# A change to a kernel

A Trainium2 kernel in raw Bass. Each change is traced through the code before it is run; then its result is given, and at the end why.

## The inputs

From the reference program:

~~~python
kernel_name = 'mk_macaron_d4_jaxref_r8_7e680e'
~~~

The reference program's inputs, by name, type and shape:

~~~text
L0_attn_x: float32 [4, 1024, 128]
L0_attn_Wq: float32 [128, 128]
L0_attn_Wk: float32 [128, 128]
L0_attn_Wv: float32 [128, 128]
L0_attn_Wfc: float32 [128, 128]
L0_ffn_router_w: float32 [8, 128]
L0_ffn_w1: float32 [8, 512, 128]
L0_ffn_b1: float32 [8, 512]
L0_ffn_w2: float32 [8, 128, 512]
L0_ffn_b2: float32 [8, 128]
L1_attn_w_qkv: float32 [128, 384]
L1_attn_w_out: float32 [128, 128]
L1_attn_b_out: float32 [128]
L1_ffn_w_gate: int32 [384, 128]
L1_ffn_w_up: int32 [384, 128]
L1_ffn_w_down: int32 [128, 384]
L2_attn_Wq: float32 [128, 128]
L2_attn_bq: float32 [128]
L2_attn_Wk: float32 [128, 128]
L2_attn_bk: float32 [128]
L2_attn_Wv: float32 [128, 128]
L2_attn_bv: float32 [128]
L2_attn_gamma: float32 []
L2_ffn_router_w: float32 [128, 8]
L2_ffn_router_b: float32 [8]
L2_ffn_w1: float32 [8, 128, 512]
L2_ffn_b1: float32 [8, 512]
L2_ffn_w2: float32 [8, 512, 128]
L2_ffn_b2: float32 [8, 128]
L3_attn_time_maa_x: float32 [128]
L3_attn_time_maa_w: float32 [128]
L3_attn_time_maa_k: float32 [128]
L3_attn_time_maa_v: float32 [128]
L3_attn_time_maa_r: float32 [128]
L3_attn_time_maa_g: float32 [128]
L3_attn_time_maa_w1: float32 [128, 160]
L3_attn_time_maa_w2: float32 [5, 32, 128]
L3_attn_time_decay: float32 [128]
L3_attn_time_decay_w1: float32 [128, 64]
L3_attn_time_decay_w2: float32 [64, 128]
L3_attn_time_faaaa: float32 [16, 8]
L3_attn_W_r: float32 [128, 128]
L3_attn_W_k: float32 [128, 128]
L3_attn_W_v: float32 [128, 128]
L3_attn_W_g: float32 [128, 128]
L3_attn_W_o: float32 [128, 128]
L3_attn_ln_gamma: float32 [128]
L3_attn_ln_beta: float32 [128]
L3_ffn_W_r: float32 [128, 128]
L3_ffn_W_k: float32 [128, 128]
L3_ffn_W_v: float32 [128, 128]
L3_ffn_mu_r: float32 [128]
L3_ffn_mu_k: float32 [128]
~~~

## The kernel

This version passes the check below. Parts that the changes do not touch are left out, as marked.

~~~python
from contextlib import ExitStack
import numpy as np
import concourse.bass as bass
import concourse.mybir as mybir
F32 = mybir.dt.float32
BF16 = mybir.dt.bfloat16
I32 = mybir.dt.int32
U32 = mybir.dt.uint32
ALU = mybir.AluOpType
ACT = mybir.ActivationFunctionType
AX = mybir.AxisListType
P = 128
B, S, D = 4, 1024, 128
T = B * S
CH = 512
TPC = CH // P
NCH = T // CH
E = 8
FF = 512
# ... lines 20 to 27 left out
ROWS = E * REGION
# ... lines 29 to 32 left out
def need(eng, sem, count):
    if isinstance(count, int) and count <= 0:
        return
    eng.wait_ge(sem, count)
def bcast(ap, shape):
    return ap.broadcast_to(shape)
def per_token(ap, n):
    return bcast(ap[:].rearrange("p (t a) -> p t a", a=1), [P, TPC, n])
class Chain:
    def __init__(self, eng, sem, start):
        self.eng, self.sem, self.count = eng, sem, start
    def then(self, ins):
        ins.then_inc(self.sem, 1)
        self.count = self.count + 1
    def wait(self):
        need(self.eng, self.sem, self.count)
# ... lines 49 to 66 left out
def open_net(nc, st, ins):
    n = Net()
    n.ins = ins
    def sb(name, shape, dt=F32):
        return st.enter_context(nc.sbuf_tensor(name, shape, dt))
# ... lines 72 to 109 left out
class Norm:
    def __init__(self, nc, st, net, tag, dest, route, across=False, settled=False, joint=False, deep=False):
        self.across, self.settled, self.joint = across, settled, joint
        def sb(name, shape, dt=F32):
            return st.enter_context(nc.sbuf_tensor(f"{tag}_norm_{name}", shape, dt))
# ... lines 115 to 132 left out
        self.xn = sb("xn", [P, XRING, TOPK, TPC, XCOLS] if route else [P, self.depth, CH])
# ... lines 134 to 147 left out
            self.over = sb("over", [P, E, NTT])
# ... lines 149 to 195 left out
    def apply(self, dve, c):
        nc = self.nc
        dve.wait_ge(self.rstd_ready, c + 1)
        if not self.settled:
            need(dve, self.xn_ready, c - self.depth + 1)
        nc.vector.scalar_tensor_tensor(self.small(self.shifts, c), self.small(self.mvs, c)[:, :, 0], -1.0,
                                       self.rstd_at(c), ALU.mult, ALU.mult).then_inc(self.shift_ready, 1)
    def spread(self, act, c):
        nc = self.nc
        act.wait_ge(self.shift_ready, c + 1)
        if self.route:
            need(act, self.turned, c - XRING + 1)
            need(act, self.scattered[c % XRING], 16 * TPC * TOPK * (c // XRING))
        elif not self.settled:
            need(act, self.turned, c - self.depth + 1)
        x, rows = self.view(self.net.x, c), self.turned_rows(c)
        for i in range(TPC):
            ins = nc.scalar.activation(rows[:, i, :], x[:, i, :], ACT.Identity, bias=self.small(self.shifts, c)[:, i:i + 1],
                                       scale=self.rstd_at(c)[:, i:i + 1])
        ins.then_inc(self.xn_ready, 1)
# ... lines 216 to 220 left out
        ins = self.nc.scalar.activation(rows[:, i, :], x[:, i, :], ACT.Identity,
                                        bias=self.small(self.shifts, c)[:, i:i + 1],
                                        scale=self.rstd_at(c)[:, i:i + 1])
        if i == TPC - 1:
            ins.then_inc(self.xn_ready, 1)
    def pick(self, dve, c, bias):
# ... lines 227 to 229 left out
        def first_of(logits, top, found, one):
# ... lines 231 to 334 left out
    def rstd_pow(self, pool, c):
        pool.wait_ge(self.var_ready, c + 1)
        if not self.settled:
            need(pool, self.xn_ready, c - self.depth + 1)
        self.nc.gpsimd.tensor_tensor(self.rstd_at(c), self.ve_at(c), self.net.nhalf[:],
                                     ALU.pow).then_inc(self.rstd_ready, 1)
# ... lines 341 to 365 left out
    def scatter(self, pool, c, tiles=range(TPC)):
        pool.wait_ge(self.placed, c + 1)
        pool.wait_ge(self.doubled, 2 * (c + 1))
        for i in tiles:
            for k in range(TOPK):
                n = self.tile_at(c, i) * TOPK + k
                self.nc.gpsimd.indirect_dma_start(
                    out=self.net.xs_rows, out_offset=bass.IndirectOffsetOnAxis(ap=self.net.pos[:, n:n + 1], axis=0),
                    in_=self.xn[:, c % XRING, k, i, :], in_offset=None).then_inc(self.scattered[c % XRING], 16)
# ... lines 375 to 377 left out
    def turn(self, pe, c):
# ... lines 379 to 381 left out
        xn = self.turned_rows(c)
# ... lines 383 to 414 left out
    def keep(self, act, c, spread=True):
# ... lines 416 to 418 left out
        if self.route:
            need(act, self.logits_ready, c)
            self.nc.scalar.activation(self.xs[:], self.tbank[:], ACT.Copy).then_inc(self.kept, 1)
            rows = self.xn[:, c % XRING]
            self.nc.scalar.activation(rows[:, 1, :, 0:D], rows[:, 0, :, 0:D], ACT.Copy).then_inc(self.doubled, 1)
            self.nc.scalar.activation(rows[:, :, :, D], self.view(self.net.back_row, c, TOPK).rearrange("p t k -> p k t"),
                                      ACT.Copy).then_inc(self.doubled, 1)
        else:
            self.nc.scalar.activation(self.view(self.dest, c), self.tbank[:].rearrange("p (t d) -> p t d", d=D),
                                      ACT.Copy).then_inc(self.kept, 1)
# ... lines 429 to 467 left out
    ins = net.ins
    return [(net.w1, ins[layer + "_w1"]), (net.bs, ins[layer + "_bs"]), (net.w2, ins[layer + "_w2"])]
def load_stage(nc, net, router):
    ins = net.ins
    with Scope(nc) as st:
        norm = Norm(nc, st, net, "ln0", net.xnT[0], True, joint=True)
# ... lines 474 to 478 left out
        first = [(net.ident, ins["ident"]), (net.rconst, ins["rconst"]), (net.L0_rw, ins["L0_rw"]), (net.tri, ins["tri"]),
# ... lines 480 to 514 left out
        def _(act):
            act.wait_ge(first_loaded, 16 * len(first))
# ... lines 517 to 543 left out
        def _(pe):
            pe.wait_ge(first_loaded, 16 * len(first))
# ... lines 546 to 558 left out
        def _(dve):
            dve.wait_ge(first_loaded, 16 * len(first))
# ... lines 561 to 580 left out
def moe_stage(nc, net, tag, layer, func, dest):
    with Scope(nc) as st:
        norm = Norm(nc, st, net, tag, dest, False) if dest is not None else None
        part = Part(nc, st, tag)
# ... lines 585 to 608 left out
        def _(sp):
            for i in range(SLOTS):
                if i % GROUP == 0:
                    first = slot_values(sp, net.slot_row, i, ROWS - P)
                need(sp, y_kept, i - RING + 1)
                sp.dma_start(xr[:, i % RING, :], net.xs_rows[bass.ds(first[i % GROUP], P), :]).then_inc(loaded[i % RING], 16)
# ... lines 615 to 624 left out
        def _(pe):
# ... lines 626 to 646 left out
            for s in range(SLOTS + 2):
# ... lines 648 to 652 left out
                if i >= 0:
                    if i % GROUP == 0:
                        first = slot_values(pe, net.slot_w, i, (E - 1) * FF)
# ... lines 656 to 659 left out
        def _(act):
            def prepare(i):
                need(act, hid_ready, i - WRING + 1)
                nc.scalar.activation(wr[:, i % WRING, :], w1[:, bass.ds(first[i % GROUP], FF)], ACT.Copy).then_inc(w_kept, 1)
                act.wait_ge(turned, i + 1)
                nc.scalar.activation(xT[:, i % 3, :], tbank[i % 2][:, 0:P], ACT.Copy).then_inc(xT_kept, 1)
            first = slot_values(act, net.slot_w, 0, (E - 1) * FF)
            prepare(0)
            prepare(1)
            for i in range(SLOTS):
                if i + 2 < SLOTS:
                    if (i + 2) % GROUP == 0:
                        first = slot_values(act, net.slot_w, i + 2, (E - 1) * FF)
# ... lines 673 to 688 left out
        def _(dve):
# ... lines 690 to 718 left out
            at = {}
# ... lines 720 to 746 left out
H = 16
HD = D // H
class Part:
    def __init__(self, nc, st, tag):
        self.nc, self.st, self.tag = nc, st, tag
    def sb(self, name, shape, dt=F32):
        return self.st.enter_context(self.nc.sbuf_tensor(f"{self.tag}_{name}", shape, dt))
# ... lines 754 to 758 left out
        part = Part(nc, st, tag + "_in")
        self.norm = Norm(nc, st, net, tag + "_in", dest, False, across=across, deep=bufs > 1)
        self.norm.tbank = bank
# ... lines 762 to 783 left out
def head_mix_stage(nc, net, tag, src, dest, router):
    with Scope(nc) as st:
        norm = Norm(nc, st, net, tag, dest, True)
        front = Returned(nc, st, net, tag, src, net.bank[6], bufs=1)
        part = Part(nc, st, tag)
# ... lines 789 to 793 left out
        top, den, rden = part.sb("top", [P, 2, H]), part.sb("den", [P, 2, H]), part.sb("rden", [P, 2, H])
# ... lines 795 to 799 left out
        qkv_bank, s_bank, m_bank, y_bank = net.bank[0:2], net.bank[2:4], net.bank[4:6], net.bank[6]
# ... lines 801 to 817 left out
        def _(pe):
# ... lines 819 to 825 left out
            def sum_scores(n):
# ... lines 827 to 831 left out
                ins.then_inc(s_ready, 1)
# ... lines 833 to 848 left out
            def project(c):
                pe.wait_ge(mixT_kept, c + 1)
                for i in range(TPC):
                    s = slice(i * P, (i + 1) * P)
                    ins = nc.tensor.matmul(y_bank[:, s], mixT[:, s], net.L0_wfc[:], start=True, stop=True)
                ins.then_inc(y_ready, 1)
# ... lines 855 to 887 left out
        def _(act):
            def keep(n):
                at = D if is_summed(n) else 2 * D
                act.wait_ge(qkv_ready, n + 1)
                need(act, mixed, n - KV + 1)
                nc.scalar.activation(kv[:, n % KV, :], qkv_bank[n % 2][:, at:at + 2 * D], ACT.Copy).then_inc(kv_kept, 1)
# ... lines 894 to 901 left out
            def keep_mix(c):
                need(act, y_ready, c)
                act.wait_ge(mix_turned, c + 1)
                nc.scalar.activation(mixT[:], y_bank[:], ACT.Copy).then_inc(mixT_kept, 1)
# ... lines 906 to 938 left out
        def _(pool):
            def times_values(n):
# ... lines 941 to 946 left out
                nc.gpsimd.tensor_tensor(prod_pv[:, a % 2, :].rearrange("p (t h d) -> p t h d", h=H, d=HD),
                                        bcast(p.rearrange("p t (h z) -> p t h z", z=1), shape),
                                        bcast(v.rearrange("p (t z) d -> p t z d", z=1), shape), ALU.mult).then_inc(pv_done, 1)
# ... lines 950 to 972 left out
        def _(dve):
            STEPS = 3
            chain = Chain(dve, own, 0)
            def times_keys(n):
                dve.wait_ge(kv_kept, n + 1)
                need(dve, s_ready, n - QK + 1)
                at = D if is_summed(n) else 0
                shape = [P, HD, H, H]
                q, k = grid(qkv_bank[n % 2][:, 0:D], H), grid(kv[:, n % KV, at:at + D], H)
                nc.vector.tensor_tensor(prod_qk[:, n % QK, :].rearrange("p (d h t) -> p d h t", h=H, t=H),
                                        bcast(q.rearrange("p d (h z) -> p d h z", z=1), shape),
                                        bcast(k.rearrange("p (d z) t -> p d z t", z=1), shape), ALU.mult).then_inc(qk_done, 1)
            def below_top(n):
                s = grid(s_bank[n % 2][:, 0:HH], H)
                dve.wait_ge(s_ready, n + 1)
                need(dve, logit_ready, n - 1)
                chain.then(nc.vector.tensor_reduce(top[:, n % 2, :], s, AX.X, ALU.max))
                chain.wait()
# ... lines 991 to 993 left out
            def share(n):
                dve.wait_ge(exp_ready, n + 1)
                chain.then(nc.vector.tensor_reduce(den[:, n % 2, :], grid(prob_of(n), H), AX.X, ALU.add))
                chain.wait()
                chain.then(nc.vector.reciprocal(rden[:, n % 2, :], den[:, n % 2, :]))
            def scale(n):
                c, i = divmod(n, TPC)
                need(dve, mix_turned, c - 1)
                chain.wait()
                nc.vector.tensor_tensor(grid(mixed_tiles[:, c % 2, i * P:(i + 1) * P], HD), grid(m_bank[n % 2][:, 0:D], HD),
                                        bcast(grid(rden[:, n % 2, :], 1), [P, H, HD]), ALU.mult).then_inc(mixed, 1)
# ... lines 1005 to 1010 left out
            def sum_values(n):
                chain.wait()
# ... lines 1013 to 1064 left out
def swiglu_stage(nc, net, tag, src, dest, router, preload=(), after_experts=False):
    with Scope(nc) as st:
        norm = Norm(nc, st, net, tag, dest, router is not None, joint=router is not None)
        router = router or Router()
        part = Part(nc, st, tag)
# ... lines 1070 to 1186 left out
        def _(dve):
# ... lines 1188 to 1197 left out
            def body(c, depth):
                before, gates = depth > 0, depth > 1 and norm.route
# ... lines 1200 to 1244 left out
HPB = S // CH
TPB = S // P
# ... lines 1247 to 1251 left out
GROUP_ROWS = P // 2
QRING = 4
HRING = 2 * QRING
LEAD = 2
MROWS = 3
VCOL = 32
HEADS_SUMMED = 3
SUM_COLS = HEADS_SUMMED * (HD + 1)
def slot(t, h, start, rows):
    at = (h // 2 % 2) * GROUP_ROWS + start
# ... lines 1262 to 1265 left out
        for at, count, p, step in runs:
# ... lines 1267 to 1269 left out
def rope_stage(nc, net, tag, src, q_parts, k_parts):
    with Scope(nc) as st:
        part = Part(nc, st, tag)
# ... lines 1273 to 1277 left out
        set_up, heads_clear, qk_ready, v_ready, turned = (
            part.sem(k) for k in ("set_up", "heads_clear", "qk_ready", "v_ready", "turned"))
# ... lines 1280 to 1282 left out
        stored = [part.sem(f"parts_stored{hf}") for hf in range(HPB)]
# ... lines 1284 to 1288 left out
        def _(sp):
            def body(c, b, hf):
# ... lines 1291 to 1298 left out
                if c >= HPB - 1 and c - HPB + 1 < HRING - 1:
                    load_head(net, sp, q_parts, k_parts, 0, c - HPB + 1)
            batches(sp, body)
            for hf in range(HPB):
                sp.wait_ge(stored[hf], 16 * 2 * NPART * B)
        @block.tensor
        def _(pe):
            def body(c, b, hf):
# ... lines 1307 to 1314 left out
                ins.then_inc(v_ready, 1)
            batches(pe, body)
        @block.scalar
        def _(act):
            def body(c, b, hf):
                need(act, stored[hf], 16 * 2 * NPART * b)
                for p in range(NPART):
                    for w in "qk":
                        act.wait_ge(part_in[w], c * NPART + p + 1)
                        nc.scalar.activation(split[w][:, hf, p, :], full[w][:, p, :], ACT.Copy).then_inc(part_out[w], 1)
                    if p == 0:
                        if c == 0:
                            act.wait_ge(set_up, 1)
                        act.wait_ge(v_ready, c + 1)
                        v = net.v1[:].rearrange("p t (h e) -> p t h e", e=HD + 1)[:, c * TPC:(c + 1) * TPC, :, 0:HD]
                        nc.scalar.activation(v, net.bank[4][:].rearrange("p (t h d) -> p t h d", h=H, d=HD),
                                             ACT.Copy).then_inc(v_kept, 1)
# ... lines 1332 to 1360 left out
                                            ALU.subtract).then_inc(part_in["q"], 1)
            batches(dve, body)
def attention_stage(nc, net, tag, dest, q_parts, k_parts, router):
    with Scope(nc) as st:
        assert router is None
        norm = Norm(nc, st, net, tag, dest, False)
        part = Part(nc, st, tag)
        RING = 5
        PAIRS = TPB // 2
        AHEAD = H - 2
        NMRING = 3
        SPANS = (3, 3, 3, 3, 2, 2)
# ... lines 1373 to 1379 stand in the diff
        rem = part.sb("m_rem", [P, 2, TPB])
# ... lines 1381 to 1387 stand in the diff
        o = part.sb("o", [P, 2, TPB, D])
        oT = part.sb("oT", [P, S])
# ... lines 1390 to 1398 stand in the diff
        first_of = [sum(SPANS[:g]) for g in range(len(SPANS))]
        def a_bank(n):
            return net.banks[:, 2 * (n % 2):2 * (n % 2) + 2, :]
        def s_bank(n):
            return net.bank[(4, 5, 7)[n % 3]]
        def span(h):
            g = max(g for g in range(len(SPANS)) if first_of[g] <= h)
            return g, h - first_of[g], SPANS[g]
        def opens(h):
            return span(h)[1] == 0
        def closes(h):
            g, at, size = span(h)
            return at == size - 1
        def closed(u):
            if u < 0:
                return 0
            b, h = divmod(u, H)
            return b * len(SPANS) + span(h)[0] + (1 if closes(h) else 0)
        def ahead(b, h):
            if h < H:
                return b, h
            return None if is_last(b, B) else (b + 1, h - H)
        def before(b, h):
            if h > 0:
                return b, h - 1
            return None if is_first(b) else (b - 1, H - 1)
        def chunk(b, hf):
            return b * HPB + hf
        def p_at(b, h, kt):
            return ((b * H + h) * TPB + kt) % RING
        a_place, s_place = {}, {("max", 0, 0): 0}
        for v in range(LEAD):
            for qt in range(TPB):
                a_place["row", *divmod(v, H), qt] = len(a_place)
        for u in range(UNITS):
            b, h = divmod(u, H)
            for kt in range(TPB):
                if u + LEAD < UNITS:
                    a_place["row", *divmod(u + LEAD, H), kt] = len(a_place)
                for hf in range(HPB):
# ... lines 1439 to 1454 stand in the diff
            a_place["y", B - 1, hf] = len(a_place)
        for hf in range(HPB):
            s_place["xn", B - 1, hf] = len(s_place)
        @block.sync
        def _(sp):
            def rows(b, h):
                sp.wait_ge(s_used, s_place["max", b, h] + 1)
                for n in range(MROWS):
                    dst = slot(net.Q, h, KROWS + n, 1).rearrange("r (a t) -> r a t", t=P)
                    sp.dma_start(dst, mparts[n * TPB:(n + 1) * TPB, h % 2, :]).then_inc(m_rows[h % 2], 16)
            def body(b):
                for h in range(H):
                    rows(b, h)
                    fetched = ahead(b, h + HRING - 1)
                    if fetched:
                        last = before(b, h)
                        if last:
                            sp.wait_ge(s_ready, s_place["score", *last, TPB - 1, HPB - 1] + 1)
                        load_head(net, sp, q_parts, k_parts, *fetched)
            sp.dma_start(pv_sel[:], net.ins["pv_sel"]).then_inc(sel_loaded, 16)
# ... lines 1475 to 1479 left out
            for n in range(HRING):
                sp.wait_ge(loaded[n], 16 * NLOADS * B * H // HRING)
            for n in range(2):
                sp.wait_ge(m_rows[n], 16 * MROWS * B * H // 2)
        @block.tensor
        def _(pe):
            def take_a(n):
                need(pe, a_used, n - 1)
                return a_bank(n)
            def take_s(n):
                need(pe, s_used, n - 2)
                return s_bank(n)
            def big(b, h, qt, hf):
                if qt == 0 and hf == 0:
                    pe.wait_ge(loaded[h % HRING], (b * (H // HRING) + h // HRING + 1) * 16 * NLOADS)
                n = a_place["row", b, h, qt]
                out = take_a(n) if hf == 0 else a_bank(n)
                ins = nc.tensor.matmul(out[:, hf, :], slot(net.Q, h, 0, KROWS)[:, qt * P:(qt + 1) * P],
                                       slot(net.K, h, 0, KROWS)[:, hf * CH:(hf + 1) * CH], start=True, stop=True)
                if hf == HPB - 1:
                    ins.then_inc(a_ready, 1)
            def turn(b, h):
                v = b * H + h
                out = take_s(s_place["max", b, h])
                pe.wait_ge(nm_split, v + 1)
                nc.tensor.matmul(out[0:MCOLS, 0:P], mcols[:, v % NMRING].rearrange("p n q -> p (n q)"), ident16[:],
                                 start=True, stop=True).then_inc(s_ready, 1)
            def small(b, h, kt, hf):
                if kt == 0 and hf == 0:
                    pe.wait_ge(m_rows[h % 2], (b * (H // 2) + h // 2 + 1) * 16 * MROWS)
                out = take_s(s_place["score", b, h, kt, hf])
                nc.tensor.matmul(out[:], slot(net.K, h, 0, KROWS + MROWS)[:, kt * P:(kt + 1) * P],
                                 slot(net.Q, h, 0, KROWS + MROWS)[:, hf * CH:(hf + 1) * CH],
                                 start=True, stop=True).then_inc(s_ready, 1)
            def pv(row):
                unit, half = divmod(row, TPB)
                pair, half = divmod(half, 2)
                b, h = divmod(unit, H)
                if pair == 0 and half == 0:
                    pe.wait_ge(v_ready, unit + 1)
                    need(pe, sums_kept, closed(unit - 1))
                if half == 0:
                    pe.wait_ge(s_used, s_place["score", b, h, 2 * pair + 1, HPB - 1] + 1)
                cols = slice(half * CH // 2, (half + 1) * CH // 2)
                for odd in range(2):
                    kt = 2 * pair + odd
                    for hf in range(HPB):
                        at = (odd * HPB + hf) * VCOL
                        q = pT[:, p_at(b, h, kt), hf * CH:(hf + 1) * CH]
                        ins = nc.tensor.matmul(pv_bank[at:at + VCOL, cols], vb[:, h, kt, :], q[:, cols],
                                               start=(opens(h) and pair == 0 and half == 0), stop=(closes(h) and pair == PAIRS - 1),
# ... lines 1531 to 1550 stand in the diff
            def project(b, hf):
                out = take_a(a_place["y", b, hf])
                pe.wait_ge(s_used, s_place["o", b, hf] + 1)
                for i in range(TPC):
                    t = slice(hf * CH + i * P, hf * CH + (i + 1) * P)
                    ins = nc.tensor.matmul(out[:, 0, i * P:(i + 1) * P], oT[:, t], net.L1_wout[:], start=True, stop=True)
                ins.then_inc(a_ready, 1)
            def turn_norm(b, hf):
                out = take_s(s_place["xn", b, hf])
                pe.wait_ge(norm.xn_ready, chunk(b, hf) + 1)
                rows = norm.turned_rows(chunk(b, hf))
                for i in range(TPC):
# ... lines 1563 to 1574 stand in the diff
                        for qt in range(TPB):
                            for hf in range(HPB):
                                big(b, h, qt, hf)
                            if h == 1 and qt == 3:
                                turn(b, 0)
                for h in range(H):
                    fetched, last, turned = ahead(b, h + LEAD), before(b, h), ahead(b, h + 1)
                    for kt in range(TPB):
                        for hf in range(HPB):
                            if fetched:
                                big(*fetched, kt, hf)
                            small(b, h, kt, hf)
                        if kt == TURN_AT and turned:
# ... lines 1588 to 1601 stand in the diff
        def _(act):
            def exp(b, h, kt):
                need(act, pv_step, ((b * H + h) * TPB + kt - RING) // 2 + 1)
                for hf in range(HPB):
                    n = s_place["score", b, h, kt, hf]
                    act.wait_ge(s_ready, n + 1)
                    nc.scalar.activation(pT[:, p_at(b, h, kt), hf * CH:(hf + 1) * CH], s_bank(n), ACT.Exp,
                                         scale=HD ** -0.5).then_inc(s_used, 1)
            def keep_max(b, h):
                n = s_place["max", b, h]
                need(act, m_rows[h % 2], (b * (H // 2) + h // 2) * 16 * MROWS)
                act.wait_ge(s_ready, n + 1)
                nc.scalar.activation(mparts[:, h % 2, :], s_bank(n)[0:MCOLS, 0:P], ACT.Copy).then_inc(s_used, 1)
            def evacuate(b, h):
                done = closed(b * H + h)
# ... lines 1617 to 1624 stand in the diff
                    act.wait_ge(a_ready, a_place["y", b - 1, hf] + 1)
                act.wait_ge(s_ready, n + 1)
                nc.scalar.activation(oT[:, hf * CH:(hf + 1) * CH], s_bank(n), ACT.Copy).then_inc(s_used, 1)
            def keep_norm(b, hf):
                n = s_place["xn", b, hf]
                act.wait_ge(s_ready, n + 1)
                nc.scalar.activation(norm.view(dest, chunk(b, hf)), s_bank(n).rearrange("p (t d) -> p t d", d=D),
                                     ACT.Copy).then_inc(s_used, 1)
            def spread(b, hf, i):
                c = chunk(b, hf)
                if i == 0:
                    act.wait_ge(norm.shift_ready, c + 1)
                    if c > 0:
                        act.wait_ge(s_ready, s_place["xn", *divmod(c - 1, HPB)] + 1)
                rows, x = norm.turned_rows(c), norm.view(net.x, c)
                ins = nc.scalar.activation(rows[:, i, :], x[:, i, :], ACT.Identity, bias=norm.small(norm.shifts, c)[:, i:i + 1],
                                           scale=norm.rstd_at(c)[:, i:i + 1])
# ... lines 1642 to 1653 stand in the diff
                for h in range(H):
                    last, turned = before(b, h), ahead(b, h + 1)
                    for kt in range(TPB):
                        exp(b, h, kt)
                        if kt == TURN_AT and turned:
# ... lines 1659 to 1668 stand in the diff
        @block.gpsimd
        def _(pool):
            def split_max(b, h):
                v = b * H + h
                steps = Chain(pool, split_step, 4 * v)
                parts, left = mcols[:, v % NMRING], nm[:, v % NMRING, :]
                if v >= NMRING:
                    pool.wait_ge(s_ready, s_place["max", *divmod(v - NMRING, H)] + 1)
                pool.wait_ge(a_used, a_place["row", b, h, TPB - 1] + 1)
                for n in range(MROWS - 1):
                    steps.then(nc.gpsimd.tensor_copy(parts[:, n, :], left))
                    steps.wait()
                    steps.then(nc.gpsimd.tensor_tensor(rem[:, n, :], left, parts[:, n, :], ALU.subtract))
# ... lines 1682 to 1696 stand in the diff
                b_out = bcast(net.L1_bout[:].rearrange("p (a d) -> p a d", a=1), [P, TPC, D])
                pool.wait_ge(a_used, a_place["y", b, hf] + 1)
                nc.gpsimd.tensor_tensor(x3, x3, b_out, ALU.add).then_inc(norm.x_whole, 1)
            def body(b):
                if is_first(b):
                    nc.gpsimd.tensor_copy(ident16[:], net.ident[:])
                    nc.gpsimd.memset(vb[:], 0.0).then_inc(v_clear, 1)
                    pool.wait_ge(v_clear, 1)
                    for h in range(LEAD):
                        copy_v(b, h)
                    split_max(b, 0)
                    for h in range(LEAD, AHEAD):
                        copy_v(b, h)
# ... lines 1710 to 1723 stand in the diff
        def _(dve):
            def largest(b, h, qt):
                v, n = b * H + h, a_place["row", b, h, qt]
                if qt == 0:
                    need(dve, nm_split, v - NMRING + 1)
# ... lines 1729 to 1763 stand in the diff
                        for qt in range(TPB):
                            largest(b, h, qt)
                for h in range(H):
                    fetched, last = ahead(b, h + LEAD), before(b, h)
# ... lines 1768 to 1779 stand in the diff
NEXP = 8
PW = 2 * P + 2
DEN_EPS = 1e-6
class Powers:
    def __init__(self, nc, net, part):
        self.nc, self.net = nc, net
        self.gamma = part.sb("gamma", [P, NEXP])
        self.bits, self.nbits = part.sb("bits", [P, NEXP, PW]), part.sb("nbits", [P, NEXP, PW])
        self.causal, self.factor = part.sb("causal", [P, P]), part.sb("factor", [P, PW])
        self.loaded, self.step = part.sem("power_loads"), part.sem("power_step")
    def load(self, sp):
        ins = self.net.ins
        for t, src in ((self.bits[:], ins["bits"]), (self.nbits[:], ins["nbits"]), (self.causal[:], ins["causal"]),
# ... lines 1793 to 1795 left out
    def squares(self, dve):
        step = Chain(dve, self.step, 0)
        dve.wait_ge(self.loaded, 64)
        step.then(self.nc.vector.memset(self.net.power[:], 1.0))
        for k in range(1, NEXP):
            before = self.gamma[:, k - 1:k]
            step.then(self.nc.vector.tensor_tensor(self.gamma[:, k:k + 1], before, before, ALU.mult))
            step.wait()
    def raise_bit(self, dve, k):
        power = self.net.power
        step = Chain(dve, self.step, NEXP + 2 * k)
# ... lines 1807 to 1811 left out
    def mask(self, dve):
        w_decay = self.net.power[:, 0:P]
        step = Chain(dve, self.step, 3 * NEXP)
        step.wait()
        step.then(self.nc.vector.tensor_tensor(w_decay, w_decay, self.causal[:], ALU.mult))
def decay_stage(nc, net, tag, src, dest, router):
    with Scope(nc) as st:
        norm = Norm(nc, st, net, tag, dest, True, across=True, joint=True)
        part = Part(nc, st, tag)
        W1 = D + 1
        power = net.power
        qT, kT, qd, kd = (part.sb(k, [P, 2, B, P]) for k in ("qT", "kT", "qd", "kd"))
        kb, aT = part.sb("kb", [P, B, D]), part.sb("aT", [P, B, P])
        v1, state = part.sb("v1", [P, 2, B, W1]), part.sb("state", [P, 2, B, W1])
        den, rden, y = part.sb("den", [P, B]), part.sb("rden", [P, B]), part.sb("y", [P, B, D])
        set_up, qk_ready, kv_ready, qk_kept, kv_biased, weighted, a_ready, at_ready = (
            part.sem(k) for k in ("set_up", "qk_ready", "kv_ready", "qk_kept", "kv_biased", "weighted", "a_ready", "at_ready"))
# ... lines 1829 to 1841 left out
        def _(pe):
# ... lines 1843 to 1847 left out
            def rows(n):
                need(pe, kv_biased, n)
                need(pe, carried, 2 * n)
                for b in range(B):
# ... lines 1852 to 1854 left out
            def scores(n):
# ... lines 1856 to 1860 left out
                ins.then_inc(a_ready, 1)
# ... lines 1862 to 1867 left out
            def sums(n):
# ... lines 1869 to 1933 left out
        def _(dve):
# ... lines 1935 to 1951 left out
            def decay(n):
                dve.wait_ge(a_ready, n + 1)
# ... lines 1954 to 1963 left out
            def divide(n):
# ... lines 1965 to 1967 left out
                for m in range(2):
                    sums = num_bank[m][:, 0:2 * W1].rearrange("p (b e) -> p b e", b=2)
# ... lines 1970 to 1974 left out
                for m in range(2):
                    sums = num_bank[m][:, 0:2 * W1].rearrange("p (b e) -> p b e", b=2)
# ... lines 1977 to 2009 left out
def rwkv_ffn_stage(nc, net, tag, src, dest, weights, out=None):
    with Scope(nc) as st:
        norm = Norm(nc, st, net, tag, dest, False) if dest is not None else None
        part = Part(nc, st, tag)
# ... lines 2014 to 2036 left out
        def _(pe):
            def keys(c):
# ... lines 2039 to 2047 left out
                pe.wait_ge(late_kept, c // HPB + 1)
                for i in range(TPC):
                    at = c * CH + i * P
                    before = late[:, c // HPB % 2, :] if begins and i == 0 else src[:, at - 1:at + P - 1]
# ... lines 2052 to 2073 left out
        def _(act):
            def first_tile_late(c):
# ... lines 2076 to 2079 left out
                nc.scalar.activation(late[:, c // HPB % 2, 1:P], src[:, c * CH:c * CH + P - 1], ACT.Copy).then_inc(late_kept, 1)
# ... lines 2081 to 2156 left out
NMIX = 5
# ... lines 2158 to 2165 left out
        self.W = {k: part.sb(f"W{k}", [P, D]) for k in ("r", "k", "v", "g", "o", "blockones", "center", "blockmean")}
# ... lines 2167 to 2178 left out
    def wait(self, eng):
        eng.wait_ge(self.loads, 16 * len(self.mats))
def time_mix_stage(nc, net, tag, src, dest, weights):
    with Scope(nc) as st:
        norm = Norm(nc, st, net, tag, dest, False)
        part = Part(nc, st, tag)
        W, K, V, R, G = range(NMIX)
# ... lines 2186 to 2203 left out
        k_ready, r_ready, v_ready, g_ready = (part.sem(f"{k}_ready") for k in "krvg")
# ... lines 2205 to 2220 left out
        def _(pe):
# ... lines 2222 to 2228 left out
            def mix(c, f):
                pe.wait_ge(m_kept, 2 * c + (1 if f in (W, K) else 2))
# ... lines 2231 to 2238 left out
            def decay_hidden(c):
                pe.wait_ge(mixed, NMIX * c + W + 1)
                need(pe, kv_done, scans(c, 0))
                nc.tensor.matmul(w_bank[0:TD, :], dw1[:], xm[:, W, :], start=True, stop=True).then_inc(w1_ready, 1)
# ... lines 2243 to 2275 left out
            def project(c):
                pe.wait_ge(yg_ready, c + 1)
                for i in range(TPC):
                    t = slice(i * P, (i + 1) * P)
                    ins = nc.tensor.matmul(out_bank[:, t], yg[:, t], W_["o"][:], start=True, stop=True)
                ins.then_inc(out_ready, 1)
# ... lines 2282 to 2284 left out
            for c in range(NCH):
                last = c - 1
# ... lines 2287 to 2323 left out
        def _(act):
# ... lines 2325 to 2341 left out
            def keep(c, dst, bank, ready, kept):
                act.wait_ge(ready, c + 1)
                nc.scalar.activation(dst[:], bank[:], ACT.Copy).then_inc(kept, 1)
            def squares(c):
                act.wait_ge(yc_ready, c + 1)
                nc.scalar.activation(yc[:], y_bank[:], ACT.Copy).then_inc(yc_kept, 1)
# ... lines 2348 to 2364 left out
            for c in range(NCH):
                last = c - 1
# ... lines 2367 to 2406 left out
        def _(dve):
            weights.wait(dve)
            chain = Chain(dve, own, 0)
            def tokens(c):
                return src[:, c * CH:(c + 1) * CH]
            def first_mix(c):
# ... lines 2413 to 2420 left out
                chain.wait()
                nc.vector.scalar_tensor_tensor(x3[:], xx[:], vec["maa_x"], cur, ALU.mult, ALU.add).then_inc(x3_ready, 1)
            def mix(c, f):
# ... lines 2424 to 2428 left out
                chain.wait()
# ... lines 2430 to 2441 left out
            def step(c, j):
# ... lines 2443 to 2446 left out
                if j == 0:
                    dve.wait_ge(wd_ready, c + 1)
                    chain.wait()
# ... lines 2450 to 2474 left out
            for c in range(NCH):
                last = c - 1
# ... lines 2477 to 2508 left out
        part = Part(nc, st, tag)
# ... lines 2510 to 2518 left out
def build(nc, ins, out):
    with Scope(nc) as st:
# ... lines 2521 to 2542 left out
        for n, stage in enumerate(stages[:STAGES]):
            if n == 5:
                tables.close()
            if n == 9:
                experts.close()
                last = TimeMixWeights(nc, net, Part(nc, st.enter_context(Scope(nc)), "mix3"))
# ... lines 2549 to 2631 left out
    arrays, ins = {}, {}
    for name, a in lay_out(inputs).items():
        arrays[f"in_{name}"] = np.ascontiguousarray(a)
        ins[name] = nc.dram_tensor(f"in_{name}", list(a.shape), mybir.dt.from_np(a.dtype), kind="ExternalInput").ap()
# ... lines 2636 to 2639 left out
~~~

## The check

Each version is built for the chip and then run in the instruction-level simulator with its race detector on. The run must end, and the outputs must be finite and agree with the reference within bounds. A version can fail by a data race, a semaphore race, a deadlock, NaN or inf, wrong values, a read of memory that it has not written, or a refusal by the build. The simulator fills memory that was never written with NaN and refuses most reads of bytes that still belong to an earlier tile.

## Change 1, to the kernel above

~~~diff
--- before.py
+++ after.py
@@ -1373,7 +1373,7 @@
         V1 = HD + 1
         UNITS = B * H
         MCOLS = MROWS * TPB
-        TURN_AT, GATHER_AT, END_AT = 4, 4, 6
+        TURN_AT, GATHER_AT, END_AT = 4, (4, 5), 6
         PV_LAG = 3
         pT = part.sb("pT", [P, RING, S])
         nm = part.sb("nm", [P, NMRING, TPB])
@@ -1381,7 +1381,10 @@
         mcols = part.sb("m_cols", [P, NMRING, MROWS, TPB], BF16)
         ident16 = part.sb("ident16", [P, P], BF16)
         mparts = part.sb("m_parts", [MCOLS, 2, P], BF16)
-        rd = part.sb("rden", [P, 2, TPB, HEADS_SUMMED])
+        INVERT_AT = GATHER_AT[-1] + 2
+        rd = part.sb("rden", [P, TPB, HEADS_SUMMED])
+        TILES_PART, SUMS_W = TPC // len(GATHER_AT), HPB * SUM_COLS
+        gathered = part.sb("gathered", [P, len(GATHER_AT), TILES_PART * SUMS_W])
         vb = part.sb("vb", [P, H, TPB, VCOL])
         sums = part.sb("sums", [P, CH])
         pv_sel = part.sb("pv_sel", [P, HPB * SUM_COLS])
@@ -1390,9 +1393,9 @@
         loaded = net.heads_loaded
         m_rows = [part.sem(f"m_rows{n}") for n in range(2)]
         experts = part.sem("experts_loaded")
-        (sel_loaded, v_clear, v_ready, a_ready, a_used, nm_split, split_step, s_ready, s_used, pv_step, sums_kept,
+        (sel_loaded, inverted, v_clear, v_ready, a_ready, a_used, nm_split, split_step, s_ready, s_used, pv_step, sums_kept,
          over_step, y_added) = (part.sem(k) for k in (
-             "sel_loaded", "v_clear", "v_ready", "a_ready", "a_used", "nm_split", "split_step", "s_ready", "s_used",
+             "sel_loaded", "inverted", "v_clear", "v_ready", "a_ready", "a_used", "nm_split", "split_step", "s_ready", "s_used",
              "pv_step", "sums_kept", "over_step", "y_added"))
         pv_bank = net.bank[6]
         block = st.block()
@@ -1439,16 +1442,17 @@
                     s_place["score", b, h, kt, hf] = len(s_place)
                 if kt == TURN_AT and u + 1 < UNITS:
                     s_place["max", *divmod(u + 1, H)] = len(s_place)
-                if kt == GATHER_AT and u > 0 and closes((u - 1) % H):
-                    a_place["sums", *divmod(u - 1, H)] = len(a_place)
+                if kt in GATHER_AT and u > 0 and closes((u - 1) % H):
+                    s_place["sums", *divmod(u - 1, H), GATHER_AT.index(kt)] = len(s_place)
                 if kt == END_AT and b > 0:
-                    if h in (0, 1):
-                        s_place["o", b - 1, h] = len(s_place)
-                    if h in (2, 3):
-                        a_place["y", b - 1, h - 2] = len(a_place)
-                    if h in (5, 7):
-                        s_place["xn", b - 1, h // 7] = len(s_place)
-        a_place["sums", B - 1, H - 1] = len(a_place)
+                    if h in (1, 2):
+                        s_place["o", b - 1, h - 1] = len(s_place)
+                    if h in (3, 4):
+                        a_place["y", b - 1, h - 3] = len(a_place)
+                    if h in (6, 8):
+                        s_place["xn", b - 1, h // 8] = len(s_place)
+        for part_no in range(len(GATHER_AT)):
+            s_place["sums", B - 1, H - 1, part_no] = len(s_place)
         for hf in range(HPB):
             s_place["o", B - 1, hf] = len(s_place)
         for hf in range(HPB):
@@ -1531,20 +1535,20 @@
                                                skip_group_check=True)
                 if half == 1:
                     ins.then_inc(pv_step, 1)
-            def gather(b, h):
+            def gather(b, h, part_no):
                 done = closed(b * H + h)
-                if done == 1:
+                if done == 1 and part_no == 0:
                     pe.wait_ge(sel_loaded, 16)
                 pe.wait_ge(sums_kept, done)
-                out = take_a(a_place["sums", b, h])
-                W = HPB * SUM_COLS
-                for i in range(TPC):
-                    ins = nc.tensor.matmul(out[:, 0, i * W:(i + 1) * W], sums[:, i * P:(i + 1) * P],
+                out = take_s(s_place["sums", b, h, part_no])
+                for j in range(TILES_PART):
+                    i = part_no * TILES_PART + j
+                    ins = nc.tensor.matmul(out[:, j * SUMS_W:(j + 1) * SUMS_W], sums[:, i * P:(i + 1) * P],
                                            pv_sel[:], start=True, stop=True)
-                ins.then_inc(a_ready, 1)
+                ins.then_inc(s_ready, 1)
             def turn_o(b, hf):
                 out = take_s(s_place["o", b, hf])
-                pe.wait_ge(a_used, a_place["sums", b, H - 1] + 1)
+                pe.wait_ge(over_step, (b + 1) * len(SPANS))
                 for i in range(TPC):
                     ins = nc.tensor.transpose(out[:, i * P:(i + 1) * P], o[:, b % 2, i * HPB + hf, :], net.ident[:])
                 ins.then_inc(s_ready, 1)
@@ -1563,12 +1567,12 @@
                     ins = nc.tensor.transpose(out[:, i * P:(i + 1) * P], rows[:, i, :], net.ident[:])
                 ins.then_inc(s_ready, 1)
             def end_of_sequence(b, h):
-                if h in (0, 1):
-                    turn_o(b, h)
-                if h in (2, 3):
-                    project(b, h - 2)
-                if h in (5, 7):
-                    turn_norm(b, h // 7)
+                if h in (1, 2):
+                    turn_o(b, h - 1)
+                if h in (3, 4):
+                    project(b, h - 3)
+                if h in (6, 8):
+                    turn_norm(b, h // 8)
             def body(b):
                 if is_first(b):
                     for h in range(LEAD):
@@ -1588,14 +1592,15 @@
                             turn(*turned)
                         if (b * H + h) * TPB + kt >= PV_LAG:
                             pv((b * H + h) * TPB + kt - PV_LAG)
-                        if kt == GATHER_AT and last and closes(last[1]):
-                            gather(*last)
+                        if kt in GATHER_AT and last and closes(last[1]):
+                            gather(*last, GATHER_AT.index(kt))
                         if kt == END_AT and not is_first(b):
                             end_of_sequence(b - 1, h)
             every_sequence(body)
             for row in range(UNITS * TPB - PV_LAG, UNITS * TPB):
                 pv(row)
-            gather(B - 1, H - 1)
+            for part_no in range(len(GATHER_AT)):
+                gather(B - 1, H - 1, part_no)
             for h in range(H):
                 end_of_sequence(B - 1, h)
         @block.scalar
@@ -1617,8 +1622,14 @@
                 act.wait_ge(pv_step, (b * H + h + 1) * PAIRS)
                 if done > 1:
                     u = b * H + h - span(h)[2]
-                    act.wait_ge(a_ready, a_place["sums", *divmod(u, H)] + 1)
+                    act.wait_ge(s_ready, s_place["sums", *divmod(u, H), len(GATHER_AT) - 1] + 1)
                 nc.scalar.activation(sums[:], pv_bank[:], ACT.Copy).then_inc(sums_kept, 1)
+            def keep_sums(b, h, part_no):
+                n = s_place["sums", b, h, part_no]
+                need(act, over_step, closed(b * H + h) - 1)
+                act.wait_ge(s_ready, n + 1)
+                nc.scalar.activation(gathered[:, part_no, :], s_bank(n)[:, 0:TILES_PART * SUMS_W],
+                                     ACT.Copy).then_inc(s_used, 1)
             def keep_o(b, hf):
                 n = s_place["o", b, hf]
                 if b > 0:
@@ -1642,12 +1653,12 @@
                 if i == TPC - 1:
                     ins.then_inc(norm.xn_ready, 1)
             def end_of_sequence(b, h, kt):
-                if kt == END_AT and h in (0, 1):
-                    keep_o(b, h)
-                if kt >= 4 and h in (4, 6):
-                    spread(b, h // 6, kt - 4)
-                if kt == END_AT and h in (5, 7):
-                    keep_norm(b, h // 7)
+                if kt == END_AT and h in (1, 2):
+                    keep_o(b, h - 1)
+                if kt >= 4 and h in (5, 7):
+                    spread(b, h // 7, kt - 4)
+                if kt == END_AT and h in (6, 8):
+                    keep_norm(b, h // 8)
             def body(b):
                 if is_first(b):
                     keep_max(b, 0)
@@ -1659,10 +1670,14 @@
                             keep_max(*turned)
                         if kt == PV_LAG - 1 and last and closes(last[1]):
                             evacuate(*last)
+                        if kt in GATHER_AT and last and closes(last[1]):
+                            keep_sums(*last, GATHER_AT.index(kt))
                         if not is_first(b):
                             end_of_sequence(b - 1, h, kt)
             every_sequence(body)
             evacuate(B - 1, H - 1)
+            for part_no in range(len(GATHER_AT)):
+                keep_sums(B - 1, H - 1, part_no)
             for h in range(H):
                 for kt in range(TPB):
                     end_of_sequence(B - 1, h, kt)
@@ -1682,15 +1697,25 @@
                     steps.wait()
                     left = rem[:, n, :]
                 nc.gpsimd.tensor_copy(parts[:, MROWS - 1, :], left).then_inc(nm_split, 1)
+            def over(b, h):
+                g, at, size = span(h)
+                pool.wait_ge(inverted, closed(b * H + h))
+                if g == 0 and b > 1:
+                    pool.wait_ge(s_ready, s_place["o", b - 2, HPB - 1] + 1)
+                pv = gathered[:].rearrange("p a (t s e) -> p (a t) s e", s=HEADS_SUMMED, e=V1)[:, :, 0:size]
+                first = first_of[g] * HD
+                nc.gpsimd.tensor_tensor(o[:, b % 2, :, first:first + size * HD].rearrange("p t (s d) -> p t s d", d=HD),
+                                        pv[:, :, :, 0:HD], bcast(rd[:, :, 0:size].rearrange("p t (s a) -> p t s a", a=1),
+                                                                     [P, TPB, size, HD]), ALU.mult).then_inc(over_step, 1)
             def copy_v(b, h):
                 need(pool, pv_step, ((b - 1) * H + h + 1) * PAIRS)
                 nc.gpsimd.tensor_copy(vb[:, h, :, span(h)[1] * V1:(span(h)[1] + 1) * V1],
                                       net.v1[:, bass.ds(b * TPB, TPB), h * (HD + 1):(h + 1) * (HD + 1)]).then_inc(v_ready, 1)
             def end_of_sequence(b, h):
-                if h in (2, 3):
-                    add_bias(b, h - 2)
-                if h in (3, 5):
-                    norm.rstd_pow(pool, chunk(b, h // 5))
+                if h in (3, 4):
+                    add_bias(b, h - 3)
+                if h in (4, 6):
+                    norm.rstd_pow(pool, chunk(b, h // 6))
             def add_bias(b, hf):
                 c = chunk(b, hf)
                 x3 = net.x[:, bass.ds(c * CH, CH)].rearrange("p (t d) -> p t d", d=D)
@@ -1710,14 +1735,17 @@
                     for h in range(1, LEAD - 1):
                         split_max(b, h)
                 for h in range(H):
-                    done, copied = ahead(b, h + LEAD - 1), ahead(b, h + AHEAD)
+                    done, copied, last = ahead(b, h + LEAD - 1), ahead(b, h + AHEAD), before(b, h)
                     if done:
                         split_max(*done)
+                    if last and closes(last[1]):
+                        over(*last)
                     if not is_first(b):
                         end_of_sequence(b - 1, h)
                     if copied:
                         copy_v(*copied)
             every_sequence(body)
+            over(B - 1, H - 1)
             for h in range(H):
                 end_of_sequence(B - 1, h)
         @block.vector
@@ -1729,35 +1757,24 @@
                 dve.wait_ge(a_ready, n + 1)
                 nc.vector.tensor_reduce(nm[:, v % NMRING, qt:qt + 1], a_bank(n).rearrange("p a t -> p (a t)"), AX.X, ALU.max,
                                         negate=True).then_inc(a_used, 1)
-            def over(b, h):
-                g, at, size = span(h)
-                n = a_place["sums", b, h]
-                chain = Chain(dve, over_step, closed(b * H + h) - 1)
-                dve.wait_ge(a_ready, n + 1)
-                if g == 0 and b > 1:
-                    dve.wait_ge(s_ready, s_place["o", b - 2, HPB - 1] + 1)
-                pv = a_bank(n)[:, 0, 0:TPC * HPB * SUM_COLS].rearrange(
-                    "p (t s e) -> p t s e", s=HEADS_SUMMED, e=V1)[:, :, 0:size]
-                rden = rd[:, g % 2, :, 0:size]
-                chain.then(nc.vector.reciprocal(rden, pv[:, :, :, HD]))
-                chain.wait()
-                first = first_of[g] * HD
-                nc.vector.tensor_tensor(o[:, b % 2, :, first:first + size * HD].rearrange("p t (s d) -> p t s d", d=HD),
-                                        pv[:, :, :, 0:HD],
-                                        bcast(rden.rearrange("p t (s a) -> p t s a", a=1), [P, TPB, size, HD]),
-                                        ALU.mult).then_inc(a_used, 1)
+            def invert(b, h):
+                size, done = span(h)[2], closed(b * H + h)
+                need(dve, over_step, done - 1)
+                dve.wait_ge(s_used, s_place["sums", b, h, len(GATHER_AT) - 1] + 1)
+                pv = gathered[:].rearrange("p a (t s e) -> p (a t) s e", s=HEADS_SUMMED, e=V1)[:, :, 0:size]
+                nc.vector.reciprocal(rd[:, :, 0:size], pv[:, :, :, HD]).then_inc(inverted, 1)
             def end_of_sequence(b, h, qt):
-                if qt == END_AT and h in (2, 3):
-                    c, n = chunk(b, h - 2), a_place["y", b, h - 2]
+                if qt == END_AT and h in (3, 4):
+                    c, n = chunk(b, h - 3), a_place["y", b, h - 3]
                     x = net.x[:, bass.ds(c * CH, CH)]
                     dve.wait_ge(a_ready, n + 1)
                     nc.vector.tensor_tensor(x, x, a_bank(n)[:, 0, :], ALU.add).then_inc(a_used, 1)
-                if qt == 2 and h in (3, 4):
-                    c = chunk(b, h - 3)
+                if qt == 2 and h in (4, 5):
+                    c = chunk(b, h - 4)
                     dve.wait_ge(norm.x_whole, c + 1)
                     norm.stats(dve, c)
-                if qt == 1 and h in (4, 6):
-                    norm.apply(dve, chunk(b, h // 6))
+                if qt == 1 and h in (5, 7):
+                    norm.apply(dve, chunk(b, h // 7))
             def body(b):
                 if is_first(b):
                     for h in range(LEAD):
@@ -1768,12 +1785,12 @@
                     for qt in range(TPB):
                         if fetched:
                             largest(*fetched, qt)
-                        if qt == GATHER_AT and last and closes(last[1]):
-                            over(*last)
+                        if qt == INVERT_AT and last and closes(last[1]):
+                            invert(*last)
                         if not is_first(b):
                             end_of_sequence(b - 1, h, qt)
             every_sequence(body)
-            over(B - 1, H - 1)
+            invert(B - 1, H - 1)
             for h in range(H):
                 for qt in range(TPB):
                     end_of_sequence(B - 1, h, qt)
~~~

### Trace

1. Diff, in order.
- Constants: `GATHER_AT` becomes (4, 5), `INVERT_AT` = 7. `rd` shrinks to [P, 8, 3]. `gathered` [P, 2, 108] is new, with `TILES_PART` = 2 and `SUMS_W` = 54. Semaphore `inverted` is new.
- Places: "sums" moves from `a_place` to `s_place` as two parts; o/y/xn move one head later.
- PE: `gather` takes a part number, uses `take_s`, increments `s_ready`; `turn_o` waits `over_step`.
- ACT: `evacuate` waits `s_ready`; `keep_sums` is new.
- Pool: `over` moves here. DVE: `invert` replaces the old `over`. Sequence-end steps shift by one head on all engines.

2. Does the ring of banks 4, 5, 7 keep one order in table, PE and ACT?
- Table at kt=4 of a unit after a closing head: score4.0 = k, score4.1 = k+1, max = k+2, sums0 = k+3. At kt=5: k+4, k+5, sums1 = k+6. At kt=6: k+7, k+8, then xn (at h=6) = k+9.
- PE issues `small`, `turn`, `pv`, `gather`, `end_of_sequence`: the same order.
- ACT issues `exp` (two increments), `keep_max`, `keep_sums`, `end_of_sequence`: the same.
- Tail: the table has sums0, sums1, o0, o1, xn0, xn1. PE does two gathers, then h=1, 2, 6, 8; ACT the same.
- Every item gives one `s_ready` and one `s_used`, since only the second matmul of a part increments. The bank of sums1 (k+6) was used by k+3, and `need(pe, s_used, n - 2)` asks for k+4 uses, so item k+3 is read out. The ring holds.

3. The "a" ring now carries rows and y only. Table at h=3, kt=6: row, y, then row 7. PE: `big`, `project`, `big`. DVE: `largest`, the x add, `largest`. The old over gave one `a_used` per sums item and that item is gone, so counts still agree. The printed lines hold no remaining `a_place["sums"...]`.

4. Shapes. Per part, 2 tiles × 54 = 108 columns, 432 bytes, inside one 2 KiB bank. Part p holds tiles 2p and 2p+1. `"p a (t s e) -> p (a t) s e"` has t=4 with step 27 and a with step 108 = 4·27, so (a t) merges to 8 entries at step 27, the old t index. Reciprocal: [P, 8, size] in and out. Product: [P, 8, size, 8] on all three operands. For size 2 the third slot is copied but not used; the selection matmul writes all 54 columns, so ACT reads written PSUM. Pool's operands `o`, `gathered`, `rd` are all SBUF, so the ban on GpSimd touching PSUM is respected.

5. `gathered`: who orders it?
- Write: `keep_sums` waits its own `s_ready`, and `over_step` ≥ closed-1. First group: 0, skipped, nothing earlier. Second group (head 5): 1, so over(0, 2) has finished reading. That over had waited `inverted` ≥ 1, so the first DVE read is finished too.
- Read by DVE: `s_used` ≥ place of part 1 + 1, all from one engine, so both parts have landed.
- Read by Pool: `inverted` ≥ closed, behind that DVE wait. Each hand-over carries a semaphore.

6. `rd`, single-buffered now: DVE overwrites it after `over_step` ≥ done-1, the previous product. Pool reads it after `inverted` ≥ done. This is closed by `need(dve, over_step, done - 1)`.

7. `sums` buffer: `evacuate` for head 5 has u = 5-3 = 2 and waits part 1 of head 2. For head 15, u = 13. For head 2 of b=1, u = 16+2-3 = 15. All are closing units. Part 0 was issued earlier, and TensorE matmuls complete in program order, so waiting for the last part covers both.

8. `o`: the old over carried waits `a_ready`, `s_ready` of o(b-2), and its chain. The middle one moved to Pool; the first is replaced by `s_used`/`inverted`; the chain by `inverted`. `turn_o(b)` waits `over_step` ≥ 6(b+1). Only `over` increments it now, once per group: b=0 gives 6, b=3 gives 24, after the last over. Groups write disjoint columns. The removed DVE chain no longer increments `over_step`, so there is no double count.

9. Can the new cross-engine loop lock? Take body (0, 3), unit 3.
- Pool first runs `split_max(4)`, needing row (4, 7), reduced in DVE body 2. Only then comes over(0, 2). So PE's `turn(4)` at kt=4 of body 3 is not behind `over`.
- ACT evacuates at kt=2; its `pv_step` 12 comes from row 23, issued by PE at kt=2. PE gathers at kt 4 and 5, ACT copies, DVE inverts after its qt=7 row, Pool multiplies.
- PE `big` at kt=2 of body 4 needs the row after invert. Invert's own wait needs only PE and ACT through kt=5 of body 3; the row ahead of it needs PE's kt=7 of body 3.
- `keep_sums` in body 6 needs over(0, 2), from Pool body 3. The tightest gaps are heads 11 and 13 and heads 13 and 15; for the first, over in Pool body 12, copy in ACT body 14.
- exp at kt=5 needs `pv_step` 4u+1, from PE kt=4, issued before part 1. Nothing returns to its waiter.

10. Does the shifted sequence end meet Pool's later over? In b ≥ 1:
- over(b-1, 15) is in Pool body 0, after DVE qt=7; `turn_o` is at body 1 kt=6.
- Pool body 3: over(b, 2) waits for DVE qt=7, then `add_bias(0)` needs y at DVE qt=6, already behind. DVE stats(0), body 4 qt=2, waits `x_whole`: available.
- Pool body 4: `add_bias(1)` after DVE qt=6, then pow(0). DVE apply(0) is in body 5 qt=1, stats(1) at qt=2. ACT spreads in body 5 kt 4 to 7, and `turn_norm(0)` is in body 6.
- Pool body 6: over(b, 5) after DVE qt=7, then pow(1); apply(1) is in body 7 qt=1, spread in 7, turn in 8. Stats, pow, apply, spread and keep keep their old relative order, all one head later. The bodies of `stats` and the depth are left out.

11. Tail. Last unit: PE pv rows, gather 0 and 1. ACT evacuates, then keeps the sums after over(3, 13), which was in Pool body 14. DVE inverts, then Pool's over gives 24. DVE h=3 y0, h=4 stats0 and y1, h=5 apply0 and stats1, h=7 apply1. Pool h=3 bias0, h=4 bias1 and pow0, h=6 pow1. Each wait names something issued without it.

12. First trip: `before(0, 0)` is None, so Pool, ACT and DVE skip. `last` is now bound in Pool's body too. `copy_v` moves behind `over` but runs 14 heads ahead; for the next sequence's head h-2 it needs `pv_step` of unit h-2, finished at PE body h-1.

13. Space: `gathered` adds 864 bytes per partition, `rd` loses 96, so growth is 768 bytes. Totals and the semaphore total lie in lines left out.

14. Weighing: no unordered access, miscount or cycle was found. The riskiest new access is ACT's overwrite of single-buffered `gathered` while Pool may still read it; `need(act, over_step, closed(b * H + h) - 1)` closes it. What remains is unseen SBUF use. The version is expected to pass.

Verdict before the run: it passes the check (chance of passing: 86 in 100).

### Result

The version passed the check. It also gave the right result on a Trainium2 chip.

## Why change 1 passed

A near version deadlocked:

~~~text
DeadlockException: Deadlock detected!
simulate(): machine quiescent with 41 timeline(s) still parked — deadlock:
  core 0 I-18577: parked on SemWait { wait: SyncWait { sync_type: semaphore, id: 119, ant_name: Some("attn1_s_ready"), wait_mode: sem_ge_imm, wait_value: Some(303), wait_reg: None }, receive_overhead_ns: 0 }
  core 0 I-20807: parked on SemWait { wait: SyncWait { sync_type: semaphore, id: 123, ant_name: Some("attn1_over_step"), wait_mode: sem_ge_imm, wait_value: Some(6), wait_reg: None }, receive_overhead_ns: 29 }
[cut]
~~~

From that version to this one (the hunks that bear on the fault; 2 others are left out):

~~~diff
--- before.py
+++ after.py
@@ -1446,10 +1446,10 @@
                     s_place["sums", *divmod(u - 1, H), GATHER_AT.index(kt)] = len(s_place)
                 if kt == END_AT and b > 0:
-                    if h in (0, 1):
-                        s_place["o", b - 1, h] = len(s_place)
-                    if h in (2, 3):
-                        a_place["y", b - 1, h - 2] = len(a_place)
-                    if h in (5, 7):
-                        s_place["xn", b - 1, h // 7] = len(s_place)
+                    if h in (1, 2):
+                        s_place["o", b - 1, h - 1] = len(s_place)
+                    if h in (3, 4):
+                        a_place["y", b - 1, h - 3] = len(a_place)
+                    if h in (6, 8):
+                        s_place["xn", b - 1, h // 8] = len(s_place)
         for part_no in range(len(GATHER_AT)):
             s_place["sums", B - 1, H - 1, part_no] = len(s_place)
@@ -1568,10 +1568,10 @@
                 ins.then_inc(s_ready, 1)
             def end_of_sequence(b, h):
-                if h in (0, 1):
-                    turn_o(b, h)
-                if h in (2, 3):
-                    project(b, h - 2)
-                if h in (5, 7):
-                    turn_norm(b, h // 7)
+                if h in (1, 2):
+                    turn_o(b, h - 1)
+                if h in (3, 4):
+                    project(b, h - 3)
+                if h in (6, 8):
+                    turn_norm(b, h // 8)
             def body(b):
                 if is_first(b):
@@ -1654,10 +1654,10 @@
                     ins.then_inc(norm.xn_ready, 1)
             def end_of_sequence(b, h, kt):
-                if kt == END_AT and h in (0, 1):
-                    keep_o(b, h)
-                if kt >= 4 and h in (4, 6):
-                    spread(b, h // 6, kt - 4)
-                if kt == END_AT and h in (5, 7):
-                    keep_norm(b, h // 7)
+                if kt == END_AT and h in (1, 2):
+                    keep_o(b, h - 1)
+                if kt >= 4 and h in (5, 7):
+                    spread(b, h // 7, kt - 4)
+                if kt == END_AT and h in (6, 8):
+                    keep_norm(b, h // 8)
             def body(b):
                 if is_first(b):
~~~

The place most likely to break is `turn_o`, which now waits `over_step` ≥ (b + 1) * 6. That count needs Pool's `over(b, 15)`, which needs DVE's `invert`. `invert` sits at `INVERT_AT` = 7, after `largest(*fetched, 7)`, and that needs PE's `big(*fetched, 7, ...)`.

In the near version PE ran `turn_o(0, 0)` in body (1, 0) at kt = 6, ahead of its own kt = 7 matmuls. The cycle was PE → `over_step` 6 → Pool → `inverted` 6 → DVE row 7 → PE.

The message fits. `over_step` 6 is likely `turn_o(0, 0)`. `s_ready` 303 is likely sync's wait before `load_head` in body (1, 1). Recounted, 283 places precede unit 16, so score (1, 0, 7, 1) has place 302, and PE had not reached it. The message names no engines.

The passing version has `if h in (1, 2): turn_o(b, h - 1)`. PE issues kt = 7 of body (1, 0) first, DVE inverts, Pool multiplies, and the wait in body (1, 1) can be met. The place table and ACT's `keep_o` moved with it, so the bank order is kept; project, bias, statistics and norm moved likewise.

The deciding rule comes from the code: a wait holds up everything later on its own engine's stream, including what its producer needs. The version also ran right on the chip.

The trace in hindsight. Step 10 decided it: "over(b-1, 15) is in Pool body 0, after DVE qt=7; `turn_o` is at body 1 kt=6". It did not spell out that DVE's qt = 7 row needs PE's kt = 7 matmul, which is why `turn_o` cannot stay at kt = 6 of body 0. Step 14 named the overwrite of `gathered` as the riskiest access instead; that access is indeed closed by its `over_step` wait.

Recounted: sums places k+3 and k+6, `over_step` 24, `pv_step` 12, and growth of 768 bytes.

Steps 10 and 13 left the bodies of `stats`, the depth and the space total to lines left out. The pass settles the space and the build, and shows no deadlock or race in the simulated run.

To carry over. When a change puts a slower chain of engines behind a wait, find where each link sits in its own engine's loop, and check that no link needs an instruction the waiting engine issues after that wait, here kt = 7 behind kt = 6.
